# A change to a kernel

A Trainium2 kernel in raw Bass. Each change is traced through the code before it is run; then its result is given, and at the end why.

## The inputs

From the reference program:

~~~python
kernel_name = 'mk_adaln_d2_jaxref_r8_0e26ff'
~~~

The reference program's inputs, by name, type and shape:

~~~text
L0_attn_x: float32 [4, 1024, 128]
L0_attn_W_in: float32 [128, 512]
L0_attn_b_in: float32 [512]
L0_attn_conv_w: float32 [256, 1, 4]
L0_attn_conv_b: float32 [256]
L0_attn_A: float32 [256, 16]
L0_attn_C: float32 [256, 16]
L0_attn_Dp: float32 [256]
L0_attn_W_out: float32 [256, 128]
L0_attn_b_out: float32 [128]
L0_ffn_w_ln1: float32 [128]
L0_ffn_Wq: float32 [128, 1024]
L0_ffn_Wkva: float32 [128, 48]
L0_ffn_Wkvb: float32 [16, 512]
L0_ffn_Wo: float32 [1024, 128]
L0_ffn_w_ln2: float32 [128]
L0_ffn_Wgate: float32 [128, 8]
L0_ffn_expert_bias: float32 [8]
L0_ffn_Wg: float32 [8, 128, 64]
L0_ffn_Wu: float32 [8, 128, 64]
L0_ffn_Wd: float32 [8, 64, 128]
L0_ffn_sWg: float32 [1, 128, 64]
L0_ffn_sWu: float32 [1, 128, 64]
L0_ffn_sWd: float32 [1, 64, 128]
L0_c: float32 [4, 128]
L0_wmod: float32 [128, 768]
L1_attn_Wd_q_w: float32 [128, 64]
L1_attn_Wd_q_b: float32 [64]
L1_attn_Wu_q_w: float32 [64, 128]
L1_attn_Wu_q_b: float32 [128]
L1_attn_Wq_r_w: float32 [64, 128]
L1_attn_Wq_r_b: float32 [128]
L1_attn_Wk_r_w: float32 [128, 128]
L1_attn_Wk_r_b: float32 [128]
L1_attn_Wd_kv_w: float32 [128, 64]
L1_attn_Wd_kv_b: float32 [64]
L1_attn_Wu_k_w: float32 [64, 128]
L1_attn_Wu_k_b: float32 [128]
L1_attn_Wu_v_w: float32 [64, 128]
L1_attn_Wu_v_b: float32 [128]
L1_attn_Wo_w: float32 [128, 128]
L1_attn_Wo_b: float32 [128]
L1_ffn_Wr: float32 [128, 8]
L1_ffn_W1: float32 [8, 128, 512]
L1_ffn_b1: float32 [8, 512]
L1_ffn_W2: float32 [8, 512, 128]
L1_ffn_b2: float32 [8, 128]
L1_ffn_fw1: float32 [128, 512]
L1_ffn_fb1: float32 [512]
L1_ffn_fw2: float32 [512, 128]
L1_ffn_fb2: float32 [128]
L1_c: float32 [4, 128]
L1_wmod: float32 [128, 768]
~~~

## The kernel

This version passes the check below. Parts that the changes do not touch are left out, as marked.

~~~python
import numpy as np
from contextlib import ExitStack, contextmanager
import concourse.bass as bass
from concourse import mybir
F32 = mybir.dt.float32
BF16 = mybir.dt.bfloat16
ALU = mybir.AluOpType
ACT = mybir.ActivationFunctionType
AX = mybir.AxisListType
B, T, D = 4, 1024, 128
N = B * T
E = 256
# ... lines 13 to 20 left out
for _name, _n in (("b_in", 4), ("conv_w", 8), ("conv_b", 2), ("Dp", 2), ("b_out", 1), ("ln1", 1), ("ln2", 1),
# ... lines 22 to 25 left out
class State:
    def vec(self, name, k=0):
        return self.vecs[:, VEC[name][0] + k:VEC[name][0] + k + 1]
def batch(b, c=None):
    return slice(b * T, (b + 1) * T) if c is None else slice(b * T + c * CH, b * T + (c + 1) * CH)
# ... lines 31 to 33 left out
        ctx.sems = []
# ... lines 35 to 40 left out
def semaphore(nc, ctx, name):
    ctx.sems.append(nc.alloc_semaphore(name))
    return ctx.sems[-1]
def begin(nc, S, A):
    with stage(nc) as ctx:
        def sb(name, shape):
            return ctx.enter_context(nc.sbuf_tensor("b_" + name, shape, F32))
        def sem(name):
            return semaphore(nc, ctx, "b_" + name)
# ... lines 50 to 78 left out
        def _(pe):
# ... lines 80 to 99 left out
            for pair in range(2):
                spread_rows(pe, S, ps, rows, pair).then_inc(spread, 2)
# ... lines 102 to 119 left out
        def _(dve):
            n = 0
            def link(ins):
                nonlocal n
                n += 1
                ins.then_inc(chain, 1)
# ... lines 126 to 160 left out
def spread_rows(pe, S, ps, rows, pair):
    for k in range(4):
        for q in range(4):
            h, at = 4 * pair + k, pair * 2 * T + q * CH + k * 128
            last = pe.matmul(ps[:, at:at + 128], S.spread[32 * q:32 * q + 32, h, :], rows[32 * q:32 * q + 32, :], start=True, stop=True)
    return last
def layernorm(nc, S, l, kind, issue=None, absorb=False):
    shift, scale = 3 * kind, 3 * kind + 1
    with stage(nc) as ctx:
# ... lines 170 to 173 left out
        sems = [semaphore(nc, ctx, f"ln{l}{kind}_{x}") for x in
                ("mean", "centered", "squared", "variance", "deviation", "inverted", "spread", "scaled", "shifted")]
        mean, centered, squared, variance, deviation, inverted, spread, scaled, shifted = sems
        absorbed = semaphore(nc, ctx, f"ln{l}{kind}_absorbed")
# ... lines 178 to 183 left out
        def _(pe):
# ... lines 185 to 192 left out
            for pair in range(2):
                spread_rows(pe, S, ps, rows, pair).then_inc(spread, 2)
            if absorb:
                W = S.latent
                pe.wait_ge(W.loaded, 16 * W.count)
                pe.wait_ge(scaled, 1)
                for g in range(NG):
                    pe.matmul(ps[:, g * D:(g + 1) * D], W.WqnT[:, g, :], W.WkvbD[:, g, :], start=True, stop=True)
                for g in range(2):
                    for h in range(2):
                        pe.matmul(ps[64 * h:64 * h + 64, CH + g * D:CH + (g + 1) * D], W.WkvbP[:, 2 * g + h, :], W.Wo[:, 2 * g + h, :], start=True, stop=True)
                pe.matmul(ps[:, CH + 2 * D:CH + 3 * D], W.WkvbD[:, NG - 1, :], W.Wo[:, NG - 1, :], start=True, stop=True).then_inc(absorbed, 1)
        @block.scalar
        def _(act):
            for b in range(B):
                act.wait_ge(centered, b + 1)
                act.activation(sq[:, batch(b)], xc[:, batch(b)], ACT.Square).then_inc(squared, 1)
            act.wait_ge(variance, B)
            act.activation(rows[:, :], ps[:, 0:128], ACT.Sqrt, bias=S.eps[:, 0:1]).then_inc(deviation, 1)
            for b in range(B):
                act.wait_ge(scaled, b + 1)
                act.activation(S.hT[:, batch(b)], S.hT[:, batch(b)], ACT.Identity,
                               bias=S.mod[:, l, shift, b:b + 1]).then_inc(shifted, 1)
        @block.vector
        def _(dve):
            for b in range(B):
                dve.wait_ge(mean, b + 1)
                dve.tensor_tensor(xc[:, batch(b)], S.xT[:, batch(b)], ps[:, batch(b)], ALU.subtract).then_inc(centered, 1)
            dve.wait_ge(deviation, 1)
            dve.reciprocal(rows[:, :], rows[:, :]).then_inc(inverted, 1)
            for b in range(B):
                dve.wait_ge(spread, b + 1)
                dve.scalar_tensor_tensor(out=S.hT[:, batch(b)], in0=xc[:, batch(b)], scalar=S.mod[:, l, scale, b:b + 1],
                                         in1=ps[:, batch(b)], op0=ALU.mult, op1=ALU.mult).then_inc(scaled, 1)
            if absorb:
                W = S.latent
                dve.wait_ge(absorbed, 1)
                dve.tensor_copy(W.Wq[:, :, 0:32], ps[:, 0:CH].rearrange("d (h r) -> d h r", r=32))
                dve.tensor_copy(W.Wvo[:, :, :].rearrange("p g d -> p (g d)"), ps[:, CH:CH + 3 * D])
def rmsnorm(nc, S, src, dst, weight, name, issue=None):
    with stage(nc) as ctx:
        sq = ctx.enter_context(nc.sbuf_tensor(f"sq_{name}", [D, N], F32))
        rows = ctx.enter_context(nc.sbuf_tensor(f"rows_{name}", [D, 128], F32))
        ps = ctx.enter_context(nc.psum_tensor(f"ps_{name}", [D, N], F32))
        squared, meansq, root, inverted, spread = [semaphore(nc, ctx, f"{name}_{x}") for x in
                                           ("squared", "meansq", "root", "inverted", "spread")]
        block = ctx.enter_context(nc.Block())
        if issue:
            @block.sync
            def _(sp):
                issue(sp)
        @block.scalar
        def _(act):
            for b in range(B):
                act.activation(sq[:, batch(b)], src[:, batch(b)], ACT.Square).then_inc(squared, 1)
            act.wait_ge(meansq, B)
            act.activation(rows[:, :], ps[:, 0:128], ACT.Sqrt, bias=S.eps[:, 0:1]).then_inc(root, 1)
        @block.tensor
        def _(pe):
            for b in range(B):
                pe.wait_ge(squared, b + 1)
                mean_rows(pe, S, ps, sq, b).then_inc(meansq, 1)
            pe.wait_ge(inverted, 1)
            for pair in range(2):
                spread_rows(pe, S, ps, rows, pair).then_inc(spread, 2)
        @block.vector
        def _(dve):
            dve.wait_ge(root, 1)
            dve.reciprocal(rows[:, :], rows[:, :]).then_inc(inverted, 1)
            for b in range(B):
                dve.wait_ge(spread, b + 1)
                dve.scalar_tensor_tensor(out=dst[:, batch(b)], in0=src[:, batch(b)], scalar=S.vec(weight),
                                         in1=ps[:, batch(b)], op0=ALU.mult, op1=ALU.mult)
def recurrent(nc, S, A):
    PAD = 3
    with ExitStack() as outer:
        xconv = outer.enter_context(nc.sbuf_tensor("xconv", [128, 2, N], F32))
        sz = outer.enter_context(nc.sbuf_tensor("sz", [128, 2, N], F32))
        A_sb = outer.enter_context(nc.sbuf_tensor("A_sb", [128, 2, 32], F32))
        CT_sb = outer.enter_context(nc.sbuf_tensor("CT_sb", [128, E], F32))
        Wout_sb = outer.enter_context(nc.sbuf_tensor("Wout_sb", [128, 2, D], F32))
        hs = outer.enter_context(nc.sbuf_tensor("hs", [128, 1 + T], F32))
# ... lines 275 to 280 stand in the diff
            failed = ctx.enter_context(nc.sbuf_tensor("failed", [1, 1], mybir.dt.int32))
            ps = [ctx.enter_context(nc.psum_tensor(f"ps_in{i}", [128, T], F32)) for i in range(3)]
            u = ctx.enter_context(nc.psum_tensor("u", [128, T], F32))
            loaded, padded, projected, evacuated, tapped, convolved, driven, stepped = [
                semaphore(nc, ctx, "ssm_" + x) for x in
                ("loaded", "padded", "projected", "evacuated", "tapped", "convolved", "driven", "stepped")]
            started, added, tanh_done, squared, residual, sloped, scanned, corrected = [
                semaphore(nc, ctx, "newton_" + x) for x in
# ... lines 289 to 294 stand in the diff
                sp.wait_ge(padded, 1)
                sp.dma_start(A_sb[:, :, 0:NS], A["A"].rearrange("(m p) n -> p m n", p=128)).then_inc(loaded, 16)
                for b in range(B):
                    sp.dma_start(CT_sb[32 * b:32 * b + NS, :], A["CT"]).then_inc(loaded, 16)
                sp.dma_start(Wout_sb[:, :, :], A["W_out"].rearrange("(m p) n -> p m n", p=128)).then_inc(loaded, 16)
                load_latent_weights(sp, S, A)
                sp.wait_ge(loaded, 16 * 6)
            @block.gpsimd
            def _(pool):
                pool.memset(A_sb[:, :, :], 0.0)
# ... lines 305 to 340 stand in the diff
                                   bias=S.vec("b_in", 2 * kind + m)).then_inc(evacuated, 1)
                act.wait_ge(scaled, 1)
                for b in range(B):
                    act.activation(S.xT[:, batch(b)], S.xT[:, batch(b)], ACT.Identity, bias=gain_bias[:, b:b + 1])
                for i in range(ROUNDS):
                    if i == 0:
                        act.wait_ge(driven, B)
                        act.activation(f[:, :], u[:, :], ACT.Tanh).then_inc(tanh_done, 1)
                    else:
                        act.wait_ge(added, i)
                        act.activation(f[:, :], v[:, :], ACT.Tanh).then_inc(tanh_done, 1)
                    act.wait_ge(tanh_done, i + 1)
                    act.activation(slope[:, :], f[:, :], ACT.Square).then_inc(squared, 1)
                act.wait_ge(judged, 4)
                act.wait_ge(corrected, ROUNDS)
                with act.If(act.value_load(failed[0:1, 0:1], min_val=0, max_val=1) > 0):
                    act.sem_inc(stepped, 1)
                    with act.Fori(0, T // STEPS) as i:
                        for j in range(STEPS):
                            act.wait_ge(stepped, i * STEPS + (j + 1))
                            act.activation(hs[:, bass.ds(i * STEPS + (j + 1), 1)], u[:, bass.ds(i * STEPS + j, 1)], ACT.Tanh,
                                           bias=hs[:, bass.ds(i * STEPS + j, 1)]).then_inc(stepped, 1)
                act.drain()
            @block.vector
# ... lines 365 to 379 stand in the diff
                                n += 1
                            else:
                                ins.then_inc(convolved, 1)
                dve.memset(hs[:, 0:1], 0.0).then_inc(started, 1)
                for i in range(ROUNDS):
                    fresh = i in (1, ROUNDS - 1)
                    if i >= 2 and not fresh:
                        dve.tensor_tensor(v[:, 1:T], v[:, 1:T], d[:, 0:T - 1], ALU.add).then_inc(added, 1)
                    if i >= 2:
                        dve.tensor_tensor(hs[:, 1:1 + T], hs[:, 1:1 + T], d[:, :], ALU.add).then_inc(corrected, 1)
                    if fresh:
                        dve.wait_ge(started, 1)
                        dve.wait_ge(corrected, i)
                        dve.tensor_tensor(v[:, :], u[:, :], hs[:, 0:T], ALU.add).then_inc(added, 1)
                    dve.wait_ge(tanh_done, i + 1)
                    if i:
                        dve.wait_ge(corrected, i)
                        dve.tensor_tensor(r[:, :], f[:, :], hs[:, 1:1 + T], ALU.subtract).then_inc(residual, 1)
                    dve.wait_ge(squared, i + 1)
                    dve.tensor_scalar(slope[:, :], slope[:, :], -1.0, 1.0, ALU.mult, ALU.add).then_inc(sloped, 1)
                    dve.wait_ge(sloped, i + 1)
                    if i == 0:
                        dve.tensor_tensor_scan(hs[:, 1:1 + T], slope[:, :], f[:, :], 0.0, ALU.mult, ALU.add).then_inc(corrected, 1)
                    else:
                        dve.wait_ge(residual, i)
                        dve.tensor_tensor_scan(d[:, :], slope[:, :], r[:, :], 0.0, ALU.mult, ALU.add).then_inc(scanned, 1)
                        dve.wait_ge(scanned, i)
                dve.tensor_tensor(hs[:, 1:1 + T], hs[:, 1:1 + T], d[:, :], ALU.add).then_inc(corrected, 1)
                dve.tensor_tensor(slope[:, :], r[:, :], r[:, :], ALU.mult).then_inc(judged, 1)
                dve.wait_ge(judged, 1)
                dve.tensor_reduce(worst[:, 0:1], slope[:, :], AX.X, ALU.max).then_inc(judged, 1)
                dve.wait_ge(worst_turned, 1)
                dve.tensor_reduce(worst[0:1, 1:2], ps[0][0:1, 0:128], AX.X, ALU.max).then_inc(judged, 1)
                dve.wait_ge(judged, 3)
                dve.tensor_scalar(failed[:, :], worst[0:1, 1:2], TOLERANCE ** 2, None, ALU.is_gt).then_inc(judged, 1)
        with stage(nc) as ctx:
            ps_y = [ctx.enter_context(nc.psum_tensor(f"ps_y{b}", [128, CH], F32)) for b in range(B)]
            ps_o = [ctx.enter_context(nc.psum_tensor(f"ps_o{b}", [128, CH], F32)) for b in range(B)]
            read, skipped, gated_first, gated, out_ready, added = [
                semaphore(nc, ctx, f"ssm_{x}") for x in ("read", "skipped", "gated_first", "gated", "out", "added")]
            block = ctx.enter_context(nc.Block())
            ORDER = (1, 0, 2, 3)
            @block.tensor
            def _(pe):
                def outputs(c, m):
                    if c or m:
                        pe.wait_ge(skipped, B * (2 * c + m))
                    for b in range(B):
                        pe.matmul(ps_y[b][:, :], CT_sb[32 * b:32 * b + 32, m * 128:(m + 1) * 128],
                                  hs[32 * b:32 * b + 32, 1 + c * CH:1 + (c + 1) * CH], start=True, stop=True).then_inc(read, 1)
                def project(c, m):
                    for k, b in enumerate(ORDER):
                        if b:
                            pe.wait_ge(gated, (B - 1) * (2 * c + m) + b)
                        else:
                            pe.wait_ge(gated_first, 2 * c + m + 1)
                        if c and m == 0:
                            pe.wait_ge(added, k + 1)
                        last = pe.matmul(ps_o[b][:, :], Wout_sb[:, m, :], xconv[:, m, batch(b, c)], start=(m == 0), stop=(m == 1))
                        if m:
                            last.then_inc(out_ready, 1)
                outputs(0, 0)
                outputs(0, 1)
                project(0, 0)
                outputs(1, 0)
                project(0, 1)
                outputs(1, 1)
                project(1, 0)
                project(1, 1)
            @block.gpsimd
            def _(pool):
                for c in range(2):
                    for m in range(2):
                        for b in range(1, B):
                            pool.wait_ge(skipped, B * (2 * c + m) + b)
                            pool.tensor_tensor(xconv[:, m, batch(b, c)], xconv[:, m, batch(b, c)], sz[:, m, batch(b, c)],
                                               ALU.mult).then_inc(gated, 1)
            @block.vector
            def _(dve):
                def skip(c, m):
                    for b in (1, 2, 3, 0):
                        dve.wait_ge(read, B * (2 * c + m) + b + 1)
                        dve.scalar_tensor_tensor(out=xconv[:, m, batch(b, c)], in0=xconv[:, m, batch(b, c)], scalar=S.vec("Dp", m),
                                                 in1=ps_y[b][:, :], op0=ALU.mult, op1=ALU.add).then_inc(skipped, 1)
                    dve.wait_ge(skipped, B * (2 * c + m + 1))
                    dve.tensor_tensor(xconv[:, m, batch(0, c)], xconv[:, m, batch(0, c)], sz[:, m, batch(0, c)], ALU.mult).then_inc(gated_first, 1)
                def add(c):
                    for k, b in enumerate(ORDER):
# ... lines 468 to 476 left out
def latent_weights(nc, ctx, S, A):
# ... lines 478 to 484 left out
    W.loaded = semaphore(nc, ctx, "l_weights_loaded")
# ... lines 486 to 500 left out
def latent_scores(nc, S, A, xn):
# ... lines 502 to 506 left out
    DIAGONAL = [i for i, (c, kt, q0, _) in enumerate(STEPS) if q0 == kt * 128]
# ... lines 508 to 518 left out
    def phase_units(n):
        out = max_units(n + 1) if n + 1 < NGR else []
        extra = (key_units((n + 2) // NG) if n + 2 < NGR and (n + 2) % NG == 0 else []) + (query_units(n + 2) if n + 2 < NGR else [])
        for k, unit in enumerate(extra):
# ... lines 523 to 531 left out
    for k, unit in enumerate([("k", 0, 1), ("q", 0, 0, 1), ("q", 0, 1, 1), ("v", 0)]):
# ... lines 533 to 537 left out
    for k, unit in enumerate(query_units(1)):
# ... lines 539 to 575 left out
    slot = {x: k for k, x in enumerate(order)}
    sums0 = nc.dram_tensor("sums0", [NGR, 128, T], F32).ap()
    inv0 = nc.dram_tensor("inverse_sums0", [NGR, HG, T], F32).ap()
    with stage(nc) as ctx:
        def sb(name, shape, dt=F32):
            return ctx.enter_context(nc.sbuf_tensor("l_" + name, shape, dt))
        def sem(name):
            return semaphore(nc, ctx, "l_" + name)
# ... lines 584 to 667 left out
        def _(pe):
            def tile(k):
                return ps_t[:, k % NB, :]
            def emit(u):
# ... lines 672 to 676 left out
                if kind == "max":
# ... lines 678 to 683 left out
                    for x, (q, k) in enumerate(((Qh, Kh), (Qh, Kl), (Ql, Kh))):
# ... lines 685 to 729 left out
            def values(n, i):
                c, kt, q0, w = STEPS[i]
                pe.wait_ge(consumed, slot["s", n, i, 1] + 1)
                if i in DIAGONAL:
                    pe.wait_ge(selected, 2 * (n * ND + DIAGONAL.index(i) + 1))
# ... lines 735 to 824 left out
        def _(act):
# ... lines 826 to 851 left out
            for n in range(NGR):
                for i, (c, kt, q0, w) in enumerate(STEPS):
# ... lines 854 to 869 left out
        def _(pool):
# ... lines 871 to 898 left out
            for n in range(NGR):
                for i, (c, kt, q0, w) in enumerate(STEPS):
# ... lines 901 to 915 left out
        def _(dve):
            def scale(b):
                dve.wait_ge(spread, b + 1)
                dve.scalar_tensor_tensor(out=xn[:, batch(b)], in0=S.hT[:, batch(b)], scalar=S.vec("ln1"),
# ... lines 920 to 1007 left out
def head_weights(nc, ctx, S, A):
# ... lines 1009 to 1014 left out
    W.loaded = semaphore(nc, ctx, "h_weights_loaded")
# ... lines 1016 to 1023 left out
def head_attention(nc, S, A):
# ... lines 1025 to 1033 left out
    for b in range(1, B):
        for k, (x, c) in enumerate(PROJECT):
# ... lines 1036 to 1042 left out
    NORM_AT = {4 * (k // 2) + k % 2: x for k, x in enumerate(NORM)}
    order = NORM + [("turn", 0)]
    for n in range(NGR):
        for i in range(NI):
            if i in TURNS and 2 * n + 1 + TURNS.index(i) < 2 * NGR:
                order.append(("turn", 2 * n + 1 + TURNS.index(i)))
# ... lines 1049 to 1051 left out
    item = {x: k for k, x in enumerate(order)}
    sums1 = nc.dram_tensor("sums1", [NGR, 128, T], F32).ap()
    inv1 = nc.dram_tensor("inverse_sums1", [NGR, HG, T], F32).ap()
    with stage(nc) as ctx:
        def sb(name, shape, dt=F32):
            return ctx.enter_context(nc.sbuf_tensor("h_" + name, shape, dt))
        def sem(name):
            return semaphore(nc, ctx, "h_" + name)
# ... lines 1060 to 1141 left out
        def _(pe):
# ... lines 1143 to 1243 left out
            for n in range(NGR):
                for i in range(NI):
                    if i in TURNS and 2 * n + 1 + TURNS.index(i) < 2 * NGR:
                        turn(2 * n + 1 + TURNS.index(i))
# ... lines 1248 to 1274 left out
        def _(act):
            def evict(key):
# ... lines 1277 to 1284 left out
                elif kind == "ka":
                    act.activation(a_[1][:, cols], ps[:, 0:CH], ACT.Identity, bias=S.vec("Wk_r_b")).then_inc(consumed, 1)
# ... lines 1287 to 1328 left out
            for n in range(NGR):
                for i in range(NI):
                    if i in TURNS and 2 * n + 1 + TURNS.index(i) < 2 * NGR:
                        turned(2 * n + 1 + TURNS.index(i))
# ... lines 1333 to 1397 left out
        def _(dve):
# ... lines 1399 to 1401 left out
            dve.tensor_tensor(bo[:, 0:1], ps_max[:, 0, 0:1], S.vec("Wo_b"), ALU.add).then_inc(cleared, 1)
# ... lines 1403 to 1455 left out
def route_weights(nc, ctx, S):
    W = S.route = State()
    W.Wg, W.bias, W.number = [ctx.enter_context(nc.sbuf_tensor("r0_" + x, [D, n], F32)) for x, n in (("W", 32), ("bias", X), ("number", X))]
    W.loaded = semaphore(nc, ctx, "r0_loaded")
# ... lines 1460 to 1467 left out
def route(nc, S, A, src, comb):
    name = "r0_"
    with stage(nc) as ctx:
        def sb(n, shape, dt=F32):
            return ctx.enter_context(nc.sbuf_tensor(name + n, shape, dt))
        def sem(n):
            return semaphore(nc, ctx, name + n)
# ... lines 1475 to 1504 left out
        def _(pe):
# ... lines 1506 to 1515 left out
            for k in range(NS2):
                for i, w in enumerate((GW.sWg, GW.sWu)):
# ... lines 1518 to 1531 left out
        def _(act):
# ... lines 1533 to 1535 left out
            def move_shared(k):
                if k >= 2:
                    act.wait_ge(sh_multiplied, k - 1)
                for i, (to, f) in enumerate(((sh_act, ACT.Silu), (sh_up, ACT.Identity))):
# ... lines 1540 to 1551 left out
        def _(dve):
            n = 0
            def link(ins):
                nonlocal n
                n += 1
                ins.then_inc(chain, 1)
# ... lines 1558 to 1592 left out
def head_state(nc, ctx, S):
# ... lines 1594 to 1603 left out
    G.ones_set, G.q_stored, G.k_stored = [semaphore(nc, ctx, "h_" + x) for x in ("ones_set", "q_stored", "k_stored")]
    G.loads = [semaphore(nc, ctx, f"h_loads{i}") for i in range(G.NBUF)]
    G.swapped = [semaphore(nc, ctx, f"h_swapped{i}") for i in range(2)]
# ... lines 1607 to 1664 left out
def move_keys_queries(act, S, ps, c, freed):
    G, cols = S.heads, slice(c * CH, (c + 1) * CH)
    act.activation(G.u[1][:, cols], ps[:, 0:CH], ACT.Identity, bias=S.vec("Wu_k_b"))
    act.activation(G.a[0][:, cols], ps[:, CH:2 * CH], ACT.Identity, bias=S.vec("Wq_r_b")).then_inc(freed, 1)
def move_values_queries(act, S, ps, b, c, freed):
    G, cols = S.heads, slice(c * CH, (c + 1) * CH)
    act.activation(G.V[b % 2][:, c * 4:c * 4 + 4, :, 0:8], ps[:, 0:CH].rearrange("p (k h d) -> p k h d", h=H, d=8), ACT.Identity)
    act.activation(G.u[0][:, cols], ps[:, CH:2 * CH], ACT.Identity, bias=S.vec("Wu_q_b")).then_inc(freed, 1)
# ... lines 1673 to 1688 left out
def gated_weights(nc, ctx, S):
# ... lines 1690 to 1697 left out
    W.loaded = semaphore(nc, ctx, "g_loaded")
# ... lines 1699 to 1707 left out
def gated_experts(nc, S, A, xn, comb):
# ... lines 1709 to 1717 left out
    for k, x in enumerate(("ct", "ka", "x0", "x1", "y0", "y1")):
        guests.append((2 * NP + 6 + k + max(0, k - 1), x, 0))
    guests.sort()
    index = {(x, b): k for k, (_, x, b) in enumerate(guests)}
# ... lines 1722 to 1724 left out
    with stage(nc) as ctx:
        def sb(name, shape, dt=F32):
            return ctx.enter_context(nc.sbuf_tensor("g_" + name, shape, dt))
        def sem(name):
            return semaphore(nc, ctx, "g_" + name)
# ... lines 1730 to 1741 left out
        def _(pool):
# ... lines 1743 to 1751 left out
            for u in (1, 0):
                mix_turn(pool, S, 0, u, mixed, 0)
                pool.wait_ge(guest_freed, index[("y1", "x1")[u], 0] + 1)
                mix_split(pool, S, 0, u, mixed, 0)
        @block.sync
        def _(sp):
# ... lines 1758 to 1760 left out
            for u in (1, 0):
                sp.wait_ge(guest_freed, index[("x1", "ka")[u], 0] + 1)
# ... lines 1763 to 1770 left out
        def _(pe):
# ... lines 1772 to 1793 left out
            def guest(kind, b):
                x = index[kind, b]
# ... lines 1796 to 1831 left out
        def _(act):
# ... lines 1833 to 1837 left out
            def square(b):
                act.wait_ge(guest_ready, index["center", b] + 1)
                act.activation(xc[:, :], ps_n[:, :], ACT.Identity).then_inc(guest_freed, 1)
                act.wait_ge(guest_freed, index["center", b] + 1)
                act.activation(sq[:, :], xc[:, :], ACT.Square).then_inc(squared, 1)
            def root(b):
                act.wait_ge(guest_ready, index["rows", b] + 1)
                act.activation(rows[0:64, :], ps_n[0:64, 0:128], ACT.Sqrt, bias=S.eps[0:64, 0:1]).then_inc(guest_freed, 1)
            def move(b):
                act.wait_ge(guest_freed, index["spread", b] + 1)
                act.activation(S.hT[:, batch(b)], S.hT[:, batch(b)], ACT.Identity, bias=S.mod[:, 1, shift, b:b + 1]).then_inc(shifted, 1)
            def evict(kind):
                act.wait_ge(guest_ready, index[kind, 0] + 1)
                if kind == "ct":
                    act.activation(G.ct[:, :], ps_n[:, :], ACT.Identity, bias=HW.bd[:, 0:1]).then_inc(guest_freed, 1)
                elif kind == "ka":
                    act.activation(G.a[1][:, :], ps_n[:, :], ACT.Identity, bias=S.vec("Wk_r_b")).then_inc(guest_freed, 1)
# ... lines 1855 to 1876 left out
        def _(dve):
# ... lines 1878 to 1897 left out
            def invert(b):
                dve.wait_ge(guest_freed, index["rows", b] + 1)
                dve.reciprocal(rows[0:64, :], rows[0:64, :]).then_inc(inverted, 1)
            def stretch(b):
                dve.wait_ge(guest_ready, index["spread", b] + 1)
# ... lines 1903 to 1918 left out
def row_scratch(nc, ctx, S):
    S.y_rows = nc.dram_tensor("y_rows", [2 * N + X * CAP, D], F32).ap()
    S.zero = ctx.enter_context(nc.sbuf_tensor("zero", [128, T], F32))
    S.rows_cleared, S.zero_set = semaphore(nc, ctx, "rows_cleared"), semaphore(nc, ctx, "zero_set")
    S.rows_count = 2 * N // T
# ... lines 1924 to 1927 left out
def capacity_weights(nc, ctx, S):
# ... lines 1929 to 1933 left out
    W.loaded, W.fb_loaded, W.experts_loaded = [semaphore(nc, ctx, "c_" + x) for x in ("loaded", "fb_loaded", "experts_loaded")]
# ... lines 1935 to 1944 left out
def capacity_experts(nc, S, A):
# ... lines 1946 to 1954 left out
    item = {x: k for k, x in enumerate(ITEMS)}
    x_rows = nc.dram_tensor("x_rows", [N, D], F32).ap()
    f_mask = nc.dram_tensor("f_mask", [1, N], BF16).ap()
    with stage(nc) as ctx:
# ... lines 1959 to 1962 left out
        def sem(name):
            return semaphore(nc, ctx, "c_" + name)
# ... lines 1965 to 2028 left out
        def _(pe):
# ... lines 2030 to 2066 left out
            def down(e):
# ... lines 2068 to 2070 left out
                for i, (j, lo, hi) in enumerate(PIECES[e]):
# ... lines 2072 to 2086 left out
            def turn(e):
# ... lines 2088 to 2090 left out
                for i, j in enumerate(TILES[e]):
# ... lines 2092 to 2159 left out
        def _(act):
# ... lines 2161 to 2163 left out
            def bend(k):
# ... lines 2165 to 2168 left out
                for half in range(2):
                    act.wait_ge(up_done, 2 * k + half + 1)
                    for f in range(2):
                        i = 2 * half + f
                        bias = S.vec("fb1", i) if kind == "fb" else S.vec("b1", 4 * x + i)
# ... lines 2174 to 2198 left out
        def _(pool):
# ... lines 2200 to 2211 left out
            for j in range(ST):
                pool.wait_ge(y_made, 1 + max(i for i, (t, _, _) in enumerate(sum(PIECES, [])) if t == j))
# ... lines 2214 to 2218 left out
        def _(dve):
            n = 0
            def link(ins):
                nonlocal n
                n += 1
                ins.then_inc(chain, 1)
# ... lines 2225 to 2230 left out
            dve.tensor_scalar(fbg[:, :], S.mod[:, 1, 5, :], S.vec("fb2"), None, ALU.mult).then_inc(bias_made, 1)
# ... lines 2232 to 2309 left out
            def weigh(e):
# ... lines 2311 to 2313 left out
                for i, (j, lo, hi) in enumerate(PIECES[e]):
# ... lines 2315 to 2349 left out
    S = State()
    with ExitStack() as ctx:
        S.xT = ctx.enter_context(nc.sbuf_tensor("xT_sb", [D, N], F32))
        S.hT = ctx.enter_context(nc.sbuf_tensor("hT", [D, N], F32))
        S.vecs = ctx.enter_context(nc.sbuf_tensor("vecs_sb", [D, NVEC], F32))
        S.mod = ctx.enter_context(nc.sbuf_tensor("mod", [D, 2, 6, B], F32))
        S.mean = ctx.enter_context(nc.sbuf_tensor("mean_mat", [D, D], F32))
        S.mean_sel = ctx.enter_context(nc.sbuf_tensor("mean_sel_sb", [D, 8, 32], F32))
        S.spread = ctx.enter_context(nc.sbuf_tensor("spread_sb", [D, 8, D], F32))
        S.ident = ctx.enter_context(nc.sbuf_tensor("ident_sb", [D, D], F32))
        S.ident_bf = ctx.enter_context(nc.sbuf_tensor("ident_bf", [D, D], BF16))
        S.center = ctx.enter_context(nc.sbuf_tensor("center_mat", [D, D], F32))
        S.eps = ctx.enter_context(nc.sbuf_tensor("eps", [D, 1], F32))
# ... lines 2363 to 2390 left out
def layout(i):
# ... lines 2392 to 2399 left out
    v = {
        "b_in": cols(i["L0_attn_b_in"]),
        "conv_w": i["L0_attn_conv_w"].reshape(2, 128, 4).transpose(1, 0, 2).reshape(128, 8),
        "conv_b": cols(i["L0_attn_conv_b"]), "Dp": cols(i["L0_attn_Dp"]), "b_out": cols(i["L0_attn_b_out"]),
# ... lines 2404 to 2469 left out
    arrays, A = {}, {}
    for name, a in layout(inputs).items():
        arrays["in_" + name] = a
        A[name] = nc.dram_tensor("in_" + name, a.shape, mybir.dt.from_np(a.dtype), kind="ExternalInput").ap()
# ... lines 2474 to 2477 left out
~~~

## The check

Each version is built for the chip and then run in the instruction-level simulator with its race detector on. The run must end, and the outputs must be finite and agree with the reference within bounds. A version can fail by a data race, a semaphore race, a deadlock, NaN or inf, wrong values, a read of memory that it has not written, or a refusal by the build. The simulator fills memory that was never written with NaN and refuses most reads of bytes that still belong to an earlier tile.

## Change 1, to the kernel above

~~~diff
--- before.py
+++ after.py
@@ -275,6 +275,8 @@
         gain_bias = outer.enter_context(nc.sbuf_tensor("gain_bias", [128, B], F32))
         with stage(nc) as ctx:
             ROUNDS, TOLERANCE, STEPS = 6, 1e-5, 64
+            PARTS = [(kind, b, m) for kind in range(2) for b in range(B) for m in range(2)]
+            BESIDE = (1, 2)
             xp = ctx.enter_context(nc.sbuf_tensor("xp", [128, 2, B, PAD + T], F32))
             v, f, r, slope, d = [ctx.enter_context(nc.sbuf_tensor("newton_" + x, [128, T], F32)) for x in ("v", "f", "r", "slope", "d")]
             worst = ctx.enter_context(nc.sbuf_tensor("worst", [128, 2], F32))
@@ -289,6 +291,7 @@
                 ("started", "added", "tanh", "squared", "residual", "sloped", "scanned", "corrected")]
             judged, worst_turned = semaphore(nc, ctx, "newton_judged"), semaphore(nc, ctx, "newton_turned")
             scaled = semaphore(nc, ctx, "ssm_scaled")
+            convolved_beside, tapped_beside = semaphore(nc, ctx, "ssm_convolved_beside"), semaphore(nc, ctx, "ssm_tapped_beside")
             block = ctx.enter_context(nc.Block())
             @block.sync
             def _(sp):
@@ -305,36 +308,50 @@
                 pool.memset(xp[:, :, :, 0:PAD], 0.0)
                 pool.memset(CT_sb[:, :], 0.0)
                 pool.drain().then_inc(padded, 1)
+                n = 0
+                for b in BESIDE:
+                    pool.wait_ge(evacuated, PARTS.index((0, b, 1)) + 1)
+                    for k in range(PAD, -1, -1):
+                        x, w, acc = xp[:, 1, b, k:k + T], S.vec("conv_w", 4 + k), xconv[:, 1, batch(b)]
+                        if k == PAD:
+                            ins = pool.tensor_scalar(acc, x, w, S.vec("conv_b", 1), ALU.mult, ALU.add)
+                        else:
+                            pool.wait_ge(tapped_beside, n)
+                            ins = pool.scalar_tensor_tensor(out=acc, in0=x, scalar=w, in1=acc, op0=ALU.mult, op1=ALU.add)
+                        if k:
+                            ins.then_inc(tapped_beside, 1)
+                            n += 1
+                        else:
+                            ins.then_inc(convolved_beside, 1)
             @block.tensor
             def _(pe):
                 def drive(b):
                     if b == 0:
                         pe.wait_ge(loaded, 16 * 6)
-                    pe.wait_ge(convolved, 2 * (b + 1))
+                    pe.wait_ge(convolved, (2, 3, 4, 6)[b])
+                    if b in BESIDE:
+                        pe.wait_ge(convolved_beside, BESIDE.index(b) + 1)
                     for c in range(2):
                         for m in range(2):
                             last = pe.matmul(u[32 * b:32 * b + 32, c * CH:(c + 1) * CH], A_sb[:, m, :],
                                              xconv[:, m, batch(b, c)], start=(m == 0), stop=(m == 1))
                     last.then_inc(driven, 1)
-                for x in range(4 * B):
-                    b, kind, m = x // 4, x // 2 % 2, x % 2
+                for x, (kind, b, m) in enumerate(PARTS):
                     if x >= 3:
                         pe.wait_ge(evacuated, x - 2)
                     for c in range(2):
                         last = pe.matmul(ps[x % 3][:, c * CH:(c + 1) * CH], S.W_in[:, (2 * kind + m) * 128:(2 * kind + m + 1) * 128],
                                          S.hT[:, batch(b, c)], start=True, stop=True)
                     last.then_inc(projected, 1)
-                    if x % 4 == 1 and b >= 2:
-                        drive(b - 2)
-                drive(B - 2)
+                    if kind and b and m:
+                        drive(b - 1)
                 drive(B - 1)
                 pe.wait_ge(judged, 2)
                 pe.transpose(ps[0][0:1, 0:128], worst[:, 0:1], S.ident[:, :]).then_inc(worst_turned, 1)
             @block.scalar
             def _(act):
                 act.wait_ge(padded, 1)
-                for x in range(4 * B):
-                    b, kind, m = x // 4, x // 2 % 2, x % 2
+                for x, (kind, b, m) in enumerate(PARTS):
                     act.wait_ge(projected, x + 1)
                     to = sz[:, m, batch(b)] if kind else xp[:, m, b, PAD:PAD + T]
                     act.activation(to, ps[x % 3][:, :], ACT.Sigmoid if kind else ACT.Identity,
@@ -365,15 +382,15 @@
             def _(dve):
                 n = 0
                 dve.tensor_scalar(gain_bias[:, :], S.mod[:, 0, 2, :], S.vec("b_out"), None, ALU.mult).then_inc(scaled, 1)
-                for b in range(B):
-                    dve.wait_ge(evacuated, 4 * b + 2)
+                for pair in (((0, 0), (0, 1)), ((1, 0), (2, 0)), ((3, 0), (3, 1))):
+                    dve.wait_ge(evacuated, PARTS.index((0,) + pair[1]) + 1)
                     for k in range(PAD, -1, -1):
-                        for m in range(2):
+                        for i, (b, m) in enumerate(pair):
                             x, w, acc = xp[:, m, b, k:k + T], S.vec("conv_w", 4 * m + k), xconv[:, m, batch(b)]
                             if k == PAD:
                                 ins = dve.tensor_scalar(acc, x, w, S.vec("conv_b", m), ALU.mult, ALU.add)
                             else:
-                                dve.wait_ge(tapped, n if k == 0 and m else n - 1)
+                                dve.wait_ge(tapped, n if k == 0 and i else n - 1)
                                 ins = dve.scalar_tensor_tensor(out=acc, in0=x, scalar=w, in1=acc, op0=ALU.mult, op1=ALU.add)
                             if k:
                                 ins.then_inc(tapped, 1)
~~~

### Trace

1. The hunks, in order.
- Hunk 1 adds `PARTS`, sixteen (kind, b, m) triples with kind outermost, and `BESIDE = (1, 2)`.
- Hunk 2 adds semaphores `convolved_beside` and `tapped_beside`.
- Hunk 3, Pool: after `padded`, it convolves m = 1 of batches 1 and 2 from `xp` into `xconv`.
- Hunk 3, PE: new `convolved` thresholds, a wait on `convolved_beside`, projection in `PARTS` order on `ps[x % 3]`, and drives moved to the kind 1 half. Act evacuates in the same order.
- Hunk 4, DVE: three pairs of (b, m) replace four batches; waits on `evacuated` and `tapped` are reindexed.

2. Projection ring. The index is x = 8·kind + 2b + m. Each `ps` tile is 1024 fp32, so two banks; three tiles and `u` fill all eight banks. At x = 3 PE waits `evacuated` 1, which frees `ps[0]` of x = 0. At x = 9 it waits 7, so x = 6 is out of `ps[0]`. At x = 15 it waits 13, so x = 12 is out. Act waits `projected` x + 1, incremented once per part in the same order. The weight columns are `(2 * kind + m) * 128` and the bias `2 * kind + m`, both from the same triple. The ring is sound, and each bank changes hands under a semaphore.

3. Could changing the order overwrite an `xp` part before its convolution? `xp` has shape [128, 2, B, PAD + T], so all eight kind 0 parts have their own bytes and are written once. `sz` also has one place per part. Nothing is recycled.

4. DVE evacuation waits. Pair 0 ends in (0, 1): `PARTS.index((0, 0, 1)) + 1` = 2, covering x = 0 and 1. Pair 1 ends in (2, 0): index 4, wait 5, covering (1, 0) at x = 2 as well. Pair 2 ends in (3, 1): index 7, wait 8. Act increments in its order, so the larger threshold includes the earlier part.

5. DVE tap chain, where `m` became `i`. First pair: k = 3 issues two ops, n = 2. At k = 2, i = 0 waits 1 (its own k = 3 op), n = 3; i = 1 waits 2, n = 4. At k = 1 the waits are 3 and 4, n = 6. At k = 0, i = 0 waits n - 1 = 5, its own k = 1 op; i = 1 waits n = 6, its own. Second pair starts at n = 6: k = 3 gives 7 and 8, k = 2 waits 7 then 8, and k = 0 waits 11 and 12. The last pair ends on 17 and 18. Every read of `acc` follows the increment of the op that wrote it. Had `and m` stayed, pair 1 would have waited 11 for its second member; the replacement by `i` avoids that.

6. Pool chain. For b = 1 it waits `evacuated` 4, so x = 3 has been written. k = 3 increments, n = 1; k = 2 waits 1, n = 2; k = 1 waits 2, n = 3; k = 0 waits 3 and increments `convolved_beside` to 1. For b = 2 it waits 6 (x = 5), k = 3 makes 4, the waits are 4, 5, 6, and `convolved_beside` becomes 2. The weights are `4 + k` and `conv_b` 1, equal to DVE's `4 * m + k` with m = 1. The windows `k:k + T` are the same.

7. Are the pad columns ordered for Pool's read? `pool.memset(xp[:, :, :, 0:PAD], 0.0)` precedes `pool.drain().then_inc(padded, 1)`, Act waits `padded`, and Pool waits on Act's `evacuated`. That closes a chain through another engine. The Trainium skill's GPSIMD Engine Reference warns that successive Pool instructions are not a barrier between cores; here each core reads only its own partitions, and waits exist besides.

8. Are Pool's operands legal? All of them are SBUF fp32: `xp`, `xconv` and `S.vec`, the latter a [128, 1] pointer scalar. No PSUM is touched. Tensor inputs start at partition 0. `tensor_scalar` and especially `scalar_tensor_tensor` on Pool are new in the printed lines, where Pool otherwise shows `tensor_tensor` and `memset`. The Trainium skill does not say whether Pool takes `scalar_tensor_tensor`. This stays an open risk for the build.

9. Coverage of `xconv`. DVE writes (0,0), (0,1), (1,0), (2,0), (3,0), (3,1); Pool writes (1,1), (2,1). Those are eight disjoint regions, with none missing. In-place `in1=acc` and `out=acc` name exactly the same bytes, so there is no partial overlap.

10. Drive thresholds. `convolved` goes to 2 after pair 0, 3 with (1, 0), 4 with (2, 0), 6 after pair 2. `(2, 3, 4, 6)[b]` matches the four drives. Drive 1 also waits `convolved_beside` 1 and drive 2 waits 2; drives 0 and 3 need only DVE. Within pair 1, (1, 0) is i = 0 and so increments first. A single engine increments each semaphore, in order, so no count can be met by another source.

11. Drive placement. `if kind and b and m` is true at x = 11, 13, 15, giving drive(0), drive(1), drive(2); then `drive(B - 1)` gives drive(3). The removed `drive(B - 2)` is replaced by x = 15. `driven` reaches 4 and Act waits `driven, B`. Drives write `u` in quadrant b, not `ps`.

12. Can a cycle form? Drive 0 stands in PE's queue after x = 11. It needs `evacuated` 2 and `loaded` 96. The loads number 1 + 4 + 1 = 6 and wait only on `padded`, which Pool increments before its new loop. Drive 2 needs `evacuated` 6 for Pool and 5 for DVE; drive 3 needs 8. All were projected before any drive. Act has no wait on `driven` before the sixteenth evacuation. No cycle.

13. PE's late transpose into `ps[0]`. x = 15 used `ps[0]`; Act evacuates it before any Newton tanh, and PE waits `judged, 2`, which depends on those. Closed by `pe.wait_ge(judged, 2)`.

14. Stage end. The new semaphores are made by `semaphore(nc, ctx, ...)`, so they enter `ctx.sems` with the rest. The lines of `stage` are left out. Pool's last op is waited on by PE in drive 2, so its write completes before `driven` 4, and everything downstream follows that.

15. Forecast. No ordering, counting or coverage fault was found. The riskiest new access is PE's read of `xconv[:, 1, batch(2)]`, written by Pool, closed by `pe.wait_ge(convolved_beside, BESIDE.index(b) + 1)`. What remains is whether the build takes `scalar_tensor_tensor` on Pool, which no printed line settles. The version is expected to pass, with a build refusal as the main alternative.

Verdict before the run: it passes the check (chance of passing: 77 in 100).

### Result

The version was refused by the build.

~~~text
ValueError: I-348: Engine Pool is invalid for TensorScalarPtr instruction. Must be DVE. A scalar_tensor_tensor runs only on the Vector engine (DVE), and the compiler refuses the program. Use nc.vector.scalar_tensor_tensor
  line 2492, in kernel: program(nc, A)
  line 2388, in program: recurrent(nc, S, A)
  line 305, in recurrent: @block.gpsimd
  line 320, in _: ins = pool.scalar_tensor_tensor(out=acc, in0=x, scalar=w, in1=acc, op0=ALU.mult, op1=ALU.add)
~~~

## Trying a fix

Step 8 left this open: the refused line is Pool's `ins = pool.scalar_tensor_tensor(...)`, which the message allows on DVE only. Keeping Pool's share needs a `tensor_scalar` product in scratch plus a `tensor_tensor` add, with a wait between. `v` and `d` are idle until the Newton rounds.

~~~diff
--- before.py
+++ after.py
@@ -317,6 +317,10 @@
                             ins = pool.tensor_scalar(acc, x, w, S.vec("conv_b", 1), ALU.mult, ALU.add)
                         else:
+                            product = (v, d)[BESIDE.index(b)]
                             pool.wait_ge(tapped_beside, n)
-                            ins = pool.scalar_tensor_tensor(out=acc, in0=x, scalar=w, in1=acc, op0=ALU.mult, op1=ALU.add)
+                            pool.tensor_scalar(product[:, :], x, w, None, ALU.mult).then_inc(tapped_beside, 1)
+                            n += 1
+                            pool.wait_ge(tapped_beside, n)
+                            ins = pool.tensor_tensor(acc, acc, product[:, :], ALU.add)
                         if k:
                             ins.then_inc(tapped_beside, 1)
~~~

Per batch `tapped_beside` rises by six: 1 for the first tap, then product and add pairs, the last add raising `convolved_beside`. Each product waits for the previous add, each add for its product. Separate scratch tiles avoid reuse across batches. DVE first writes `v` and `d` after `tanh_done`, hence after `driven` 4 and Pool's adds. The build passed the first `tensor_scalar` on Pool; a later refusal or another hidden fault is the remaining risk. Chance of passing: 87 in 100.

The patched version passed the check.

The run confirms that the build takes the split form on Pool and that the check finds no race or wrong value; the patched version was not run on a chip. The patch cures the fault and gives up the fused tap, using two instructions. "Each product waits for the previous add" is false for the first product of each batch, which waits for the `k == PAD` tap. A separate scratch tile could stand for `v` and `d`, if SBUF has room for it; the printed lines do not show how much is free.

## Why change 1 failed

The deciding rule comes from the message: a `scalar_tensor_tensor` is a TensorScalarPtr instruction and runs only on the Vector engine. Before change 1, the m = 1 convolution of batches 1 and 2 stood in the Vector queue with the rest, so its taps were on the engine that takes them. No semaphore or memory order is involved.

On a chip. The build refuses this version, so no program exists and nothing reaches a chip.

The trace in hindsight. Step 8 visited the right line and named the right instruction, then left it: "This stays an open risk for the build." Step 15 weighed it as the lesser alternative and forecast a pass on sound ordering and counts. The forecast leaned on the legality of the operands, SBUF fp32 throughout, although step 8 had noted that the instruction itself was unsettled. The printed kernel pointed the right way: every visible `scalar_tensor_tensor` is issued from `dve`, while Pool's visible arithmetic is `tensor_tensor`. That is evidence, not proof, and deserved more weight than a side remark. Step 8 also put `tensor_scalar` under the same doubt; the patched version keeps it on Pool and passes, so that half was harmless. The recounts in steps 2, 5, 6, 10 and 12 hold, but none of them bears on the refusal.

To carry over. When work moves from the Vector queue to Pool, check each instruction by name for whether Pool accepts it, apart from its operands: the message shows that `scalar_tensor_tensor` is for DVE only, while the fp32 `tensor_scalar` product (`ALU.mult`) followed by a `tensor_tensor` add (`ALU.add`) used here builds there.
